# FFN mixing matmul moved from float32 to split float16 operands, with the weight split done in the attention phase

A Trainium2 kernel in raw Bass, reviewed for correctness before it was run.

## The reference

~~~python
import numpy as np
import jax
import jax.numpy as jnp
def _softmax(x, axis=-1):
    return jax.nn.softmax(x, axis=axis)
def _gelu(x):
    return jax.nn.gelu(x, approximate=True)
def _silu(x):
    return jax.nn.silu(x)
def _sigmoid(x):
    return jax.nn.sigmoid(x)
def _layernorm(x, axis=-1, eps=1e-05):
    m = jnp.mean(x, axis=axis, keepdims=True)
    v = jnp.var(x, axis=axis, keepdims=True)
    return (x - m) / jnp.sqrt(v + eps)
def _scatter_add(tgt, idx, src, axis=0):
    return tgt.at[idx].add(src)
def _segment_sum(src, seg, n):
    return jax.ops.segment_sum(src, seg, n)
kernel_name = 'mk_sandwich_d1_jaxref_r2_2c6d74'
def setup_inputs(seed: int=0):
    np.random.seed(seed)
    _w = jnp.asarray
    def _L0_attn_setup():
        import jax, jax.numpy as jnp
        import numpy as np
        NUM_HEADS = 16
        key = jax.random.key(seed)
        ks = jax.random.split(key, 9)
        B, S, D = (2, 1024, 1024)
        scale = 1.0 / np.sqrt(D).astype(np.float32)
        x = jax.random.normal(ks[0], (B, S, D), jnp.float32)
        wq = jax.random.normal(ks[1], (D, D), jnp.float32) * scale
        wk = jax.random.normal(ks[2], (D, D), jnp.float32) * scale
        wv = jax.random.normal(ks[3], (D, D), jnp.float32) * scale
        wo = jax.random.normal(ks[4], (D, D), jnp.float32) * scale
        bq = jax.random.normal(ks[5], (D,), jnp.float32) * 0.02
        bk = jax.random.normal(ks[6], (D,), jnp.float32) * 0.02
        bv = jax.random.normal(ks[7], (D,), jnp.float32) * 0.02
        bo = jax.random.normal(ks[8], (D,), jnp.float32) * 0.02
        return {'x': x, 'wq': wq, 'bq': bq, 'wk': wk, 'bk': bk, 'wv': wv, 'bv': bv, 'wo': wo, 'bo': bo}
    _L0_attn_in = _L0_attn_setup()
    def _L0_ffn_setup():
        import jax, jax.numpy as jnp
        import numpy as np
        B, T, D = (4, 512, 1024)
        N, S, H = (8, 8, 8)
        ETA = 1.0
        key = jax.random.key(seed)
        ks = jax.random.split(key, 9)
        return {'x': jax.random.normal(ks[0], (B, T, D), jnp.float32), 'select_weight': jax.random.normal(ks[1], (N, D, S), jnp.float32) / D, 'select_mean_diff': jax.random.normal(ks[2], (N, D), jnp.float32) / D, 'imp_center': jax.random.normal(ks[3], (N,), jnp.float32), 'imp_slope': jax.random.normal(ks[4], (N,), jnp.float32) * 5.0, 'lora_update': jax.random.normal(ks[5], (N, D, H), jnp.float32) * 0.02, 'lora_degen': jax.random.normal(ks[6], (N, D, H), jnp.float32) * 0.02, 'bias_w': jax.random.normal(ks[7], (N, D), jnp.float32) * 0.02, 'debias_w': jax.random.normal(ks[8], (N, D), jnp.float32) * 0.02}
    _L0_ffn_in = _L0_ffn_setup()
    _d = {'L0_attn_x': _L0_attn_in['x'], 'L0_attn_wq': _L0_attn_in['wq'], 'L0_attn_bq': _L0_attn_in['bq'], 'L0_attn_wk': _L0_attn_in['wk'], 'L0_attn_bk': _L0_attn_in['bk'], 'L0_attn_wv': _L0_attn_in['wv'], 'L0_attn_bv': _L0_attn_in['bv'], 'L0_attn_wo': _L0_attn_in['wo'], 'L0_attn_bo': _L0_attn_in['bo'], 'L0_ffn_select_weight': _L0_ffn_in['select_weight'], 'L0_ffn_select_mean_diff': _L0_ffn_in['select_mean_diff'], 'L0_ffn_imp_center': _L0_ffn_in['imp_center'], 'L0_ffn_imp_slope': _L0_ffn_in['imp_slope'], 'L0_ffn_lora_update': _L0_ffn_in['lora_update'], 'L0_ffn_lora_degen': _L0_ffn_in['lora_degen'], 'L0_ffn_bias_w': _L0_ffn_in['bias_w'], 'L0_ffn_debias_w': _L0_ffn_in['debias_w']}
    _x0 = _d['L0_attn_x']
    _d['L0_attn_x'] = jax.random.normal(jax.random.fold_in(jax.random.key(seed), 1), (2, 2048, 1024), dtype=_x0.dtype)
    del _x0
    return _d
def reference(L0_attn_x, L0_attn_wq, L0_attn_bq, L0_attn_wk, L0_attn_bk, L0_attn_wv, L0_attn_bv, L0_attn_wo, L0_attn_bo, L0_ffn_select_weight, L0_ffn_select_mean_diff, L0_ffn_imp_center, L0_ffn_imp_slope, L0_ffn_lora_update, L0_ffn_lora_degen, L0_ffn_bias_w, L0_ffn_debias_w):
    def _L0_attn_ref(x, wq, bq, wk, bk, wv, bv, wo, bo):
        import jax, jax.numpy as jnp
        import numpy as np
        NUM_HEADS = 16
        B, S, D = x.shape
        H = NUM_HEADS
        hd = D // H
        inv_sqrt_hd = jnp.float32(1.0 / np.sqrt(hd))
        q = (x @ wq.T + bq).reshape(B, S, H, hd)
        k = (x @ wk.T + bk).reshape(B, S, H, hd)
        v = (x @ wv.T + bv).reshape(B, S, H, hd)
        scores = jnp.einsum('bqhd,bkhd->bhqk', q, k) * inv_sqrt_hd
        causal = jnp.triu(jnp.ones((S, S), dtype=bool), k=1)
        scores = jnp.where(causal[None, None, :, :], -jnp.inf, scores)
        probs = jax.nn.softmax(scores, axis=-1)
        attn = jnp.einsum('bhqk,bkhd->bqhd', probs, v).reshape(B, S, D)
        return attn @ wo.T + bo
    def _L0_ffn_ref(x, select_weight, select_mean_diff, imp_center, imp_slope, lora_update, lora_degen, bias_w, debias_w):
        import jax, jax.numpy as jnp
        import numpy as np
        B, T, D = (4, 512, 1024)
        N, S, H = (8, 8, 8)
        ETA = 1.0
        x_diff = x[:, None, :, :] - select_mean_diff[None, :, None, :]
        x_diff = x_diff / jnp.linalg.norm(x_diff, axis=3, keepdims=True)
        cont = jnp.einsum('nds,bntd->bnts', select_weight, x_diff) ** 2
        score = cont.sum(axis=-1)
        gate = jax.nn.sigmoid(imp_slope[None, :, None] * (score - imp_center[None, :, None]))
        sel_scale = gate.max(axis=1)[..., None]
        sel_idx = gate.argmax(axis=1)
        debias = jnp.take(debias_w, sel_idx, axis=0)
        bias = jnp.take(bias_w, sel_idx, axis=0)
        upd = jnp.take(lora_update, sel_idx, axis=0)
        dgn = jnp.take(lora_degen, sel_idx, axis=0)
        x_debias = x - debias
        mod_x = jnp.einsum('btdh,btd->bth', upd, x_debias)
        degen_up = jnp.einsum('btdh,bth->btd', dgn, mod_x)
        mod_x_bias = ETA * (bias + degen_up)
        return (1.0 - sel_scale) * x + sel_scale * mod_x_bias
    x = L0_attn_x
    x = x + _layernorm(_L0_attn_ref(_layernorm(x, axis=-1), L0_attn_wq, L0_attn_bq, L0_attn_wk, L0_attn_bk, L0_attn_wv, L0_attn_bv, L0_attn_wo, L0_attn_bo), axis=-1)
    x = x + _layernorm(_L0_ffn_ref(_layernorm(x, axis=-1), L0_ffn_select_weight, L0_ffn_select_mean_diff, L0_ffn_imp_center, L0_ffn_imp_slope, L0_ffn_lora_update, L0_ffn_lora_degen, L0_ffn_bias_w, L0_ffn_debias_w), axis=-1)
    return x
_drawn_inputs = setup_inputs
def setup_inputs(seed=0):
    import zlib
    import numpy as np
    out = dict(_drawn_inputs(seed))
    spreads = {}
    factors = {'L0_attn_bq': 4.513, 'L0_attn_bk': 8.0, 'L0_ffn_debias_w': 5.239}
    for name, (base, spread) in spreads.items():
        noise = np.random.default_rng([zlib.crc32(name.encode()), seed]).standard_normal(out[name].shape)
        drawn = base * np.exp(spread * noise) if base else spread * noise
        out[name] = jnp.asarray(drawn.astype(out[name].dtype))
    for name, factor in factors.items():
        out[name] = (out[name] * factor).astype(out[name].dtype)
    return out
~~~

## The kernel before

This version passed the check below.

Parts that the change does not touch are left out, as marked.

~~~python
import math
from contextlib import ExitStack
import concourse.bass as bass
from concourse import mybir
ALU = mybir.AluOpType
ACT = mybir.ActivationFunctionType
F32 = mybir.dt.float32
F16 = mybir.dt.float16
BF16 = mybir.dt.bfloat16
AX_X = mybir.AxisListType.X
P = 128
B, S, D, H = 2, 2048, 1024, 16
HD = D // H
BH = B * H
KT = D // P
EPS = 1e-5
TOK = 512
SUB = TOK // P
NC = S // TOK
QT = S // P
N_EXP, N_SEL, N_LOW = 8, 8, 8
FF = N_EXP * N_SEL + N_EXP * N_LOW + N_EXP
MIX = N_EXP * N_LOW + N_EXP
X_SCALE, W_SCALE, QKV_SCALE, P_SCALE = 2.0 ** 4, 2.0 ** 8, 2.0 ** 3, 2.0 ** 8
LOG_P_SCALE = math.log(P_SCALE)
MAX_SCALE = 2.0 ** 5
PROJ_UNSCALE = QKV_SCALE / (X_SCALE * W_SCALE)
SOFTMAX_SCALE = HD ** -0.5 / QKV_SCALE ** 2
OUT_UNSCALE = 1.0 / (QKV_SCALE * W_SCALE)
def project_phase(nc, x, w_qkv, b_cols, b_v, ident_in, q_scratch, k_scratch, v_scratch):
    with ExitStack() as ctx:
        sb = lambda name, shape, dt: ctx.enter_context(nc.sbuf_tensor(name, shape, dt))
        psum = lambda name, shape: ctx.enter_context(nc.psum_tensor(name, shape, F32))
        sem = lambda name: ctx.enter_context(nc.semaphore(name))
        NT = B * NC
        N_QK = 2 * D // P
        N_V = SUB * D // 512
        WRING = 3
        QK_BANKS = 4
# ... lines 40 to 101 left out
        def _(sp):
# ... lines 103 to 105 left out
            load_tokens(x_view[0, 0])
            sp.dma_start(ident[:], ident_in).then_inc(consts_loaded, 16)
            sp.dma_start(bias_cols[:], b_cols).then_inc(consts_loaded, 16)
            sp.dma_start(bv_row[:], b_v.partition_broadcast(P)).then_inc(consts_loaded, 16)
# ... lines 110 to 139 left out
        def _(pool):
            nc.gpsimd.memset(eps[:], EPS).then_inc(set_done, 1)
            nc.gpsimd.memset(minus_half[:], -0.5).then_inc(set_done, 1)
            pool.wait_ge(set_done, 2)
            for i in range(4):
                pool.sem_inc(qk_stored[i], 16)
# ... lines 146 to 159 left out
        def _(dve):
# ... lines 161 to 171 left out
            def norm_apply(n):
# ... lines 173 to 175 left out
                for s in range(SUB):
                    nc.vector.tensor_scalar(x_norm[:, s, :], x_in[:, s, :], moments[:, s, 0:1], rstd[:, s:s + 1],
                                            ALU.subtract, ALU.mult).then_inc(x_norm_done, 1)
            def xt_low(n, b, k):
                dve.wait_ge(xt_hi_done, KT * n + k + 1)
                nc.vector.scalar_tensor_tensor(xt_lo[:, b, k, :], tr_ps[k % 2][:], X_SCALE, xt_hi[:, b, k, :],
                                               ALU.mult, ALU.subtract).then_inc(xt_lo_done, 1)
            def split_weight(m, k):
                n = m * KT + k
                dve.wait_ge(w_hi_done, n + 1)
                nc.vector.scalar_tensor_tensor(w_lo[:, m, k, :], w_raw[:, n % WRING, :], W_SCALE, w_hi[:, m, k, :],
                                               ALU.mult, ALU.subtract).then_inc(w_lo_done, 1)
            def step(n, c, b, first, last):
                if first:
# ... lines 190 to 232 left out
        def _(act):
            def xt_high(n, b, k):
                act.wait_ge(tr_done, KT * n + k + 1)
                nc.scalar.activation(xt_hi[:, b, k, :], tr_ps[k % 2][:], ACT.Copy, scale=X_SCALE).then_inc(
                    xt_hi_done, 1)
            def split_weight(m, k):
                n = m * KT + k
                act.wait_ge(w_loaded[n % WRING], 16 * (n // WRING + 1))
                nc.scalar.activation(w_hi[:, m, k, :], w_raw[:, n % WRING, :], ACT.Copy, scale=W_SCALE).then_inc(
                    w_hi_done, 1)
            def step(n, c, b, first, last):
# ... lines 244 to 248 left out
                for j in range(N_QK):
# ... lines 250 to 255 left out
                    nc.scalar.activation(qk_full[:, j % 4, :], qk_ps[j % 4][:], ACT.Identity,
                                         bias=bias_scaled[:, j:j + 1], scale=PROJ_UNSCALE).then_inc(qk_full_done, 1)
                    nc.scalar.activation(qk_split[:, j % 4, 0, :], qk_ps[j % 4][:], ACT.Identity,
                                         bias=bias_scaled[:, j:j + 1], scale=PROJ_UNSCALE).then_inc(qk_hi_done, 1)
                    if not last and j >= KT:
                        xt_high(n + 1, 1 - b, j - KT)
# ... lines 262 to 272 left out
        def _(pe):
# ... lines 274 to 285 left out
            def step(n, c, b, first, last):
                if first:
# ... lines 288 to 291 left out
                    for k in range(KT):
                        pe.wait_ge(xt_lo_done, k + 1)
                        pe.wait_ge(w_lo_done, k + 1)
                        for j in range(QK_BANKS):
                            mm = qk_products(j, b, k)
                            if k == KT - 1:
                                mm.then_inc(qk_ps_done, 1)
                        if k + 2 < KT:
                            transposes(0, k + 2)
                else:
                    pe.wait_ge(xt_lo_done, KT * n + KT)
                for j in range(QK_BANKS if first else 0, N_QK):
# ... lines 304 to 306 left out
                    for k in range(KT):
                        mm = qk_products(j, b, k)
                    mm.then_inc(qk_ps_done, 1)
                    if not last and j >= KT:
                        if j == KT:
# ... lines 312 to 315 left out
                for j in range(N_V):
# ... lines 317 to 319 left out
                    for k in range(KT):
# ... lines 321 to 324 left out
                        mm = nc.tensor.matmul(v_ps[j % 2][:], xt_hi[:, b, k, toks], w_hi[:, 2, k, cols], start=False,
                                              stop=(k == KT - 1))
                    mm.then_inc(v_ps_done, 1)
            tiles(pe, step)
GQ = 4
N_GROUPS = QT // GQ
BANK = 512
BANKS = []
# ... lines 333 to 337 left out
NB = len(BANKS)
NU = NB // 2
FIRST_BANK = [min(b for b in range(NB) if BANKS[b][0][0] == g) for g in range(N_GROUPS)]
LAST_BANK = [max(b for b in range(NB) if BANKS[b][0][0] == g) for g in range(N_GROUPS)]
UNIT_COLS = [(BANKS[2 * u][0][3] if len(BANKS[2 * u]) == 1 else 0,
              BANK + sum((GQ * g + GQ - t) * P for g, _, t, _ in BANKS[2 * u + 1])) for u in range(NU)]
CHUNKS = [(t, k, min(GQ, t + 1 - k)) for t in range(QT) for k in range(0, t + 1, GQ)]
N_CHUNKS = len(CHUNKS)
LAST_CHUNK = [max(i for i in range(N_CHUNKS) if CHUNKS[i][0] // GQ == g) for g in range(N_GROUPS)]
ROW_LAG = 4
ITEMS = []
# ... lines 349 to 355 left out
ITEMS_BEFORE = ITEMS[:ITEMS.index(("row", 1)) + 1]
BESIDE_FIRST = beside_units([(*item, 0) for item in ITEMS[len(ITEMS_BEFORE):]] + [(*item, 1) for item in ITEMS])
BESIDE = beside_units([(*item, 1) for item in ITEMS])
MAX_BANKS = 3
CUT = [lo + (hi - lo) * 6 // 8 // P * P for lo, hi in UNIT_COLS]
MAX_LOADS, REST_LOADS = 4, 3
SLOTS = 3
assert all(FIRST_BANK[i] // 2 > u for u, kind, i, n in BESIDE_FIRST if kind == "row" and n == 0)
WO_RING = 4
P_SLOTS = 6
LAG = 4
LOW_LAG = 3
OUTPUT_UNIT = [(b + 1) // 2 + LAG - 1 for b in LAST_BANK]
def attend_phase(nc, q_scratch, k_scratch, v_scratch, o_scratch, mask_in, fin):
    with ExitStack() as ctx:
        sb = lambda name, shape, dt: ctx.enter_context(nc.sbuf_tensor(name, shape, dt))
        psum = lambda name, shape: ctx.enter_context(nc.psum_tensor(name, shape, F32))
        sem = lambda name: ctx.enter_context(nc.semaphore(name))
# ... lines 374 to 395 left out
        consts_loaded = sem("consts_loaded_b")
        max_loaded = [sem(f"max_loaded{i}") for i in slots]
        rest_loaded = [sem(f"rest_loaded{i}") for i in slots]
        set_done = sem("set_done_b")
        rows_set = [sem(f"rows_set{i}") for i in slots]
        fin_loaded = sem("fin_loaded")
        w_loaded = [sem(f"wo_loaded{i}") for i in range(WO_RING)]
        w_hi_done = sem("wo_hi_done")
        w_lo_done = sem("wo_lo_done")
        chunk_ps_done = sem("chunk_ps_done")
        chunk_done = sem("chunk_done")
        group_max_done = sem("group_max_done")
        max_cols_done = sem("max_cols_done")
        row_ps_done = sem("row_ps_done")
# ... lines 410 to 424 left out
                head(3 * i + 3, 0, i + 1, False, False)
            head(BH - 1, 1, BH // SLOTS, False, True)
        def items(u, first, last):
            return [] if last else [item for unit, *item in (BESIDE_FIRST if first else BESIDE) if unit == u]
        def max_bank(kind, i, slot):
            return max_ps[(len(ITEMS) * slot + ITEMS.index((kind, i))) % MAX_BANKS]
        SETS, ROWS = 5, 4
        block = ctx.enter_context(nc.Block())
        @block.sync
        def _(sp):
            sp.dma_start(fin["ident"][:], fin["ident_in"]).then_inc(consts_loaded, 16)
            sp.dma_start(mask[:], mask_in).then_inc(consts_loaded, 16)
            def load(n, slot):
# ... lines 438 to 441 left out
                for part, rows in enumerate(halves):
                    sp.dma_start(by_feature(q_hi2, rows), q_part(0)).then_inc(max_loaded[slot], 16)
                    sp.dma_start(by_feature(k_both, rows), k_part(part)).then_inc(max_loaded[slot], 16)
                sp.dma_start(by_feature(q_lo_max, halves[0]), q_part(1)).then_inc(rest_loaded[slot], 16)
                sp.dma_start(by_feature(k_hi_one, halves[0]), k_part(0)).then_inc(rest_loaded[slot], 16)
                sp.dma_start(v_one[slot][:, :, :, 0:HD], v_scratch[n].rearrange("p t (l f) -> p t l f", l=2)).then_inc(
                    rest_loaded[slot], 16)
# ... lines 449 to 453 left out
            for tile, source in fin["loads"]:
                sp.dma_start(tile, source).then_inc(fin_loaded, 16)
            for k in range(WO_RING):
                sp.dma_start(fin["w_raw"][:, k, :], fin["w_view"][k]).then_inc(w_loaded[k], 16)
            store(0, 0)
            load(SLOTS, 0)
# ... lines 460 to 463 left out
            for n in range(BH - 4, BH - 1):
                store(n, n % SLOTS)
                if n + SLOTS < BH:
                    load(n + SLOTS, n % SLOTS)
            for slot in slots:
                sp.wait_ge(o_stored[slot], 16 * (len(range(slot, H, SLOTS)) + 1))
            sp.dma_start(fin["o_in0"][:].rearrange("p (h f) -> p h f", f=HD), fin["o_view"][0, 0]).then_inc(fin_loaded, 16)
            for k in range(WO_RING, KT):
                sp.wait_ge(w_lo_done, k - WO_RING + 1)
                sp.dma_start(fin["w_raw"][:, k % WO_RING, :], fin["w_view"][k]).then_inc(w_loaded[k % WO_RING], 16)
            store(BH - 1, (BH - 1) % SLOTS)
            sp.wait_ge(fin_loaded, 16 * (len(fin["loads"]) + 1))
            for slot in slots:
                sp.wait_ge(o_stored[slot], 16 * (len(range(slot, BH, SLOTS)) + 1))
        @block.tensor
        def _(pe):
            def bank_free(kind, i, n):
                at = ITEMS.index((kind, i)) - MAX_BANKS
# ... lines 482 to 489 left out
            def chunk_scores(i, n, slot, use):
# ... lines 491 to 499 left out
                if diagonal:
                    mm = nc.tensor.matmul(bank[:, w - P:w], ident_bf[:], mask[:], start=False, stop=True)
                mm.then_inc(chunk_ps_done, 1)
            def max_row(g, n, slot):
                pe.wait_ge(max_cols_done, N_GROUPS * n + g + 1)
                bank_free("row", g, n)
                for b in range(GQ):
                    mm = nc.tensor.matmul(max_bank("row", g, slot)[0:HD + 1, b * P:(b + 1) * P], max_cols[:, b, :], ident_f16[:],
                                          start=True, stop=True)
                mm.then_inc(row_ps_done, 1)
            def scores(u, n, slot, use):
                if u == 0:
                    pe.wait_ge(rows_set[slot], ROWS)
                    pe.wait_ge(rest_loaded[slot], 16 * REST_LOADS * use + 16 * REST_LOADS)
                if not isinstance(n, int) or NU * n + u >= 2:
                    pe.wait_ge(exp_done, NU * n + u - 1)
                for b in (2 * u, 2 * u + 1):
                    if b in FIRST_BANK:
                        pe.wait_ge(row_done, N_GROUPS * n + BANKS[b][0][0] + 1)
                    for g, kb, t, at in BANKS[b]:
# ... lines 520 to 526 left out
                        if kb == t:
                            mm = nc.tensor.matmul(dst[:, 0:P], mask[:], ident_bf[:], start=False, stop=True)
                mm.then_inc(st_done, 1)
            def times_v(b, n, slot):
                u = b // 2
# ... lines 532 to 539 left out
                for g, kb, t0, at in BANKS[b]:
                    at += b % 2 * BANK
                    for t in range(t0, GQ * g + GQ):
# ... lines 543 to 546 left out
                        mm = nc.tensor.matmul(dst, p_hi[u % P_SLOTS][:, rows], v_one[slot][:, kb, 0, 0:HD + 1], start=False,
                                              stop=(b == LAST_BANK[g] and t == GQ * g + GQ - 1))
                mm.then_inc(pv_done, 1)
            def maxima(kind, i, n, slot, use):
                if kind == "chunk":
# ... lines 552 to 581 left out
            pe.wait_ge(consts_loaded, 32)
            pe.wait_ge(set_done, SETS)
            for kind, i in ITEMS_BEFORE:
                maxima(kind, i, 0, 0, 0)
            heads(pe, head)
        @block.vector
        def _(dve):
            nc.vector.memset(max_cols[:], 0.0).then_inc(set_done, 1)
            nc.vector.memset(zeros[:], 0.0).then_inc(set_done, 1)
            nc.vector.memset(exp_bias[:], LOG_P_SCALE).then_inc(set_done, 1)
            for i in slots:
                nc.vector.memset(v_one[i][:, :, 0, HD:HD + 1], 1.0).then_inc(rows_set[i], 1)
                nc.vector.memset(v_one[i][:, :, 1, HD:HD + 1], 0.0).then_inc(rows_set[i], 1)
            dve.wait_ge(consts_loaded, 32)
            nc.vector.tensor_copy(ident_bf[:], fin["ident"][:]).then_inc(set_done, 1)
            nc.vector.tensor_copy(ident_f16[:], fin["ident"][:]).then_inc(set_done, 1)
            dve.wait_ge(set_done, SETS)
            def maxima(i, n, slot):
                t, k0, blocks = CHUNKS[i]
# ... lines 601 to 604 left out
                if i == LAST_CHUNK[g]:
# ... lines 606 to 611 left out
                    nc.vector.tensor_scalar(max_cols[:, :, HD], group_max[:, g, :], -1.0 / MAX_SCALE, None,
                                            ALU.mult).then_inc(max_cols_done, 1)
            def low_last(u, n):
                cols = slice(CUT[u], UNIT_COLS[u][1])
                dve.wait_ge(hi_done, NU * n + u + 1)
                nc.vector.tensor_tensor(p_lo[u % P_SLOTS][:, cols], probs[u % P_SLOTS][:, cols], p_hi[u % P_SLOTS][:, cols],
                                        ALU.subtract).then_inc(lo1_done, 1)
            def output(g, n, slot, use):
                dve.wait_ge(pv_done, NB * n + LAST_BANK[g] + 1)
# ... lines 621 to 624 left out
                nc.vector.tensor_tensor(o_head[slot][:, GQ * g:GQ * g + GQ, :], o_ps[:, :, 0:HD],
                                        inv_sum[:].unsqueeze(2).broadcast_to([P, GQ, HD]), ALU.mult).then_inc(o_done, 1)
            def split_weight(k, part):
                if part == 0:
                    dve.wait_ge(w_loaded[k % WO_RING], 16 * (k // WO_RING + 1))
                    nc.vector.tensor_scalar(fin["w_hi"][:, k, :], fin["w_raw"][:, k % WO_RING, :], W_SCALE, None, ALU.mult).then_inc(
                        w_hi_done, 1)
                else:
                    dve.wait_ge(w_hi_done, k + 1)
                    nc.vector.scalar_tensor_tensor(fin["w_lo"][:, k, :], fin["w_raw"][:, k % WO_RING, :], W_SCALE, fin["w_hi"][:, k, :],
                                                   ALU.mult, ALU.subtract).then_inc(w_lo_done, 1)
            def head(n, slot, use, first, last):
                for u in range(NU):
                    if u >= LOW_LAG:
                        low_last(u - LOW_LAG, n)
                    elif not first:
                        low_last(u - LOW_LAG + NU, n - 1)
                    some = [(i, ahead) for kind, i, ahead in items(u, first, last) if kind == "chunk"]
# ... lines 643 to 648 left out
                            output(g, n - 1, (slot + 2) % SLOTS, use - (slot == 0))
                    for i, ahead in some[-1:]:
                        maxima(i, n + ahead, (slot + ahead) % SLOTS)
                    if last and u < 2 * KT:
                        split_weight(u // 2, u % 2)
                if last:
                    for u in range(NU - LOW_LAG, NU):
                        low_last(u, n)
                    output(N_GROUPS - 1, n, slot, use)
            for kind, i in ITEMS_BEFORE:
                if kind == "chunk":
                    maxima(i, 0, 0)
            heads(dve, head)
        @block.scalar
        def _(act):
            act.wait_ge(set_done, SETS)
            def max_row(g, n, slot):
                act.wait_ge(row_ps_done, N_GROUPS * n + g + 1)
                nc.scalar.activation(q_lo_max[slot][HD:HD + 1, g * BANK:(g + 1) * BANK], max_bank("row", g, slot)[HD:HD + 1, :],
                                     ACT.Copy).then_inc(row_done, 1)
            def exponentials(u, n):
# ... lines 670 to 674 left out
                nc.scalar.activation(probs[u % P_SLOTS][:, cols], st_ps[u % 2][:, cols], ACT.Exp, bias=exp_bias[:],
                                     scale=SOFTMAX_SCALE).then_inc(exp_done, 1)
            def high(u, n):
                act.wait_ge(exp_done, NU * n + u + 1)
# ... lines 679 to 696 left out
            for slot in slots:
                act.wait_ge(rows_set[slot], ROWS)
            for kind, g in ITEMS_BEFORE:
                if kind == "row":
# ... lines 701 to 703 left out
        def _(pool):
# ... lines 705 to 709 left out
            def low_first(u, n):
                pool.wait_ge(hi_done, NU * n + u + 1)
                cols = slice(UNIT_COLS[u][0], CUT[u])
                nc.gpsimd.tensor_tensor(p_lo[u % P_SLOTS][:, cols], probs[u % P_SLOTS][:, cols], p_hi[u % P_SLOTS][:, cols],
                                        ALU.subtract).then_inc(lo0_done, 1)
            def head(n, slot, use, first, last):
                for u in range(NU):
                    low_first(u, n)
            heads(pool, head)
def finish_inputs(nc, ctx, x, o_scratch, wo, b_o, ident_in, ffn_in, ffn_probe, ffn_mix, own_in, rank_in, center, slope):
    sb = lambda name, shape, dt: ctx.enter_context(nc.sbuf_tensor(name, shape, dt))
    fin = dict(
        ident=sb("ident_bc", [P, P], F32),
        w_raw=sb("wo_raw", [P, WO_RING, D], F32),
        w_hi=sb("wo_hi", [P, KT, D], F16),
        w_lo=sb("wo_lo", [P, KT, D], F16),
        bo_row=sb("bo_row", [P, D], F32),
        ffn_w=sb("ffn_w", [P, KT, FF], F32),
        probe=sb("probe", [P, KT, 2 * N_EXP], F32),
        mix_w=sb("mix_w", [MIX, D], F32),
        own=sb("own", [2 * N_EXP, FF], F32),
        rank=sb("rank", [P, N_EXP], F32),
        center_row=sb("center_row", [P, N_EXP], F32),
        slope_row=sb("slope_row", [P, N_EXP], F32),
        o_in0=sb("o_in0", [P, D], F32),
        x_in0=sb("x_in_c0", [P, D], F32),
        ident_in=ident_in,
        w_view=wo.rearrange("(k p) o -> k p o", p=P),
        x_view=x.rearrange("(b t p) d -> b t p d", b=B, t=QT),
        o_view=o_scratch.rearrange("(b h) p (t f) -> b t p h f", b=B, f=HD))
    fin["loads"] = [(fin["bo_row"][:], b_o.partition_broadcast(P)),
                 (fin["ffn_w"][:], ffn_in.rearrange("(k p) o -> p k o", p=P)),
                 (fin["probe"][:], ffn_probe.rearrange("(k p) o -> p k o", p=P)),
                 (fin["mix_w"][:], ffn_mix), (fin["own"][:], own_in), (fin["rank"][:], rank_in),
                 (fin["center_row"][:], center.partition_broadcast(P)), (fin["slope_row"][:], slope.partition_broadcast(P)),
                 (fin["x_in0"][:], fin["x_view"][0, 0])]
    return fin
def finish_phase(nc, fin, out):
    with ExitStack() as ctx:
        sb = lambda name, shape, dt: ctx.enter_context(nc.sbuf_tensor(name, shape, dt))
        psum = lambda name, shape: ctx.enter_context(nc.psum_tensor(name, shape, F32))
        sem = lambda name: ctx.enter_context(nc.semaphore(name))
        NT = B * QT
        HALF = 512
        halves = [slice(0, HALF), slice(HALF, D)]
        SEL, LOW, DIF = slice(0, 64), slice(64, 128), slice(128, 136)
        ident, w_hi, w_lo, bo_row = fin["ident"], fin["w_hi"], fin["w_lo"], fin["bo_row"]
        ffn_w, probe, mix_w, own, rank = fin["ffn_w"], fin["probe"], fin["mix_w"], fin["own"], fin["rank"]
        center_row, slope_row = fin["center_row"], fin["slope_row"]
        ones = sb("ones", [2 * N_EXP, P], F32)
        own_dots = sb("own_dots", [2 * N_EXP, FF], F32)
        offsets = sb("offsets", [P, FF], F32)
        eps = sb("eps_c", [P, 1], F32)
        minus_half = sb("minus_half_c", [P, 1], F32)
# ... lines 764 to 780 left out
        neg_mean = sb("neg_mean", [P, 3], F32)
        shift = sb("shift", [P, 3], F32)
        dots = sb("dots", [P, 2 * 64], F32)
        dots2 = sb("dots2", [P, 64], F32)
        select = sb("select", [P, 10, N_EXP], F32)
        sel_scale = [sb(f"sel_scale{i}", [P, 1], F32) for i in range(2)]
        sel_rest = [sb(f"sel_rest{i}", [P, 1], F32) for i in range(2)]
        top_rank = sb("top_rank", [P, 1], F32)
        mix = sb("mix", [P, MIX], F32)
        mix_t = sb("mix_t", [MIX, P], F32)
        ot_ps = [psum(f"ot_ps{i}", [P, HALF]) for i in range(2)]
        proj_ps = [psum(f"proj_ps{i}", [P, HALF]) for i in range(2)]
        ffn_ps = [psum(f"ffn_ps{i}", [P, HALF]) for i in range(2)]
        dots_ps = psum("dots_ps", [P, FF])
        mix_ps = psum("mix_ps", [MIX, P])
        set_done = sem("set_done_c")
        ones_done = sem("ones_done")
        own_ps_done = sem("own_ps_done")
        own_done = sem("own_done")
        offsets_ps_done = sem("offsets_ps_done")
        offsets_done = sem("offsets_done")
        tile_loaded = [sem(f"tile_loaded{i}") for i in range(4)]
        ot_ps_done = sem("ot_ps_done")
# ... lines 804 to 845 left out
        def _(sp):
            def load(m, t, r):
                sp.dma_start(o_in[r][:].rearrange("p (h f) -> p h f", f=HD), o_view[r % 2, t]).then_inc(
                    tile_loaded[r], 16)
                sp.dma_start(x_in[r][:], x_view[r % 2, t]).then_inc(tile_loaded[r], 16)
# ... lines 851 to 865 left out
        def _(pe):
# ... lines 867 to 875 left out
            def project(m, r, h):
# ... lines 877 to 880 left out
                for k in range(KT):
# ... lines 882 to 885 left out
                    mm = nc.tensor.matmul(proj_ps[h][:], ot_hi[r % 2][:, k, :], w_hi[:, k, halves[h]], start=False,
                                          stop=(k == KT - 1))
                mm.then_inc(proj_done, 1)
            def transpose_x2(m, r):
                pe.wait_ge(x2_done, m + 1)
                for h in range(2):
                    if h == 0 and (not isinstance(m, int) or m > 1):
                        pe.wait_ge(mixed_done, 2 * m - 2)
                    for k in range(4):
                        at = slice((4 * h + k) * P, (4 * h + k + 1) * P)
                        tr = nc.tensor.transpose(ffn_ps[h][:, k * P:(k + 1) * P], x2[r][:, at], ident[:])
                    tr.then_inc(x2t_ps_done, 1)
            def ffn_dots(m):
# ... lines 899 to 901 left out
                if not isinstance(m, int) or m > 0:
                    pe.wait_ge(mix_done, m)
                for k in range(KT):
                    mm = nc.tensor.matmul(dots_ps[:], x2t[:, k, :], ffn_w[:, k, :], start=(k == 0),
                                          stop=(k == KT - 1))
                mm.then_inc(dots_ps_done, 1)
            def mix_transpose(m):
                pe.wait_ge(mix_done, m + 1)
                nc.tensor.transpose(mix_ps[:], mix[:], ident[:]).then_inc(mix_ps_done, 1)
            def ffn_mix_out(m):
                pe.wait_ge(mix_t_done, m + 1)
                for h in range(2):
                    nc.tensor.matmul(ffn_ps[h][:], mix_t[:], mix_w[:, halves[h]], start=True, stop=True).then_inc(
                        ffn_done, 1)
            def step(m, t, r, has):
                if has(-2):
                    transpose_x2(m - 2, (r + 2) % 4)
                if has(-3):
                    mix_transpose(m - 3)
                if has(0) and not has(-1):
# ... lines 922 to 932 left out
            transpose_attention(0, 0)
            for k in range(KT):
                mm = nc.tensor.matmul(dots_ps[0:2 * N_EXP, :], probe[:, k, :], ffn_w[:, k, :], start=(k == 0),
                                      stop=(k == KT - 1))
            mm.then_inc(own_ps_done, 1)
            pe.wait_ge(own_done, 1)
            pe.wait_ge(ones_done, 1)
            nc.tensor.matmul(dots_ps[:], ones[:], own_dots[:], start=True, stop=True).then_inc(offsets_ps_done, 1)
            tiles(pe, step)
        @block.vector
        def _(dve):
            nc.vector.memset(ones[:], 1.0).then_inc(ones_done, 1)
            def attention_low(m, r):
                for h in range(2):
                    dve.wait_ge(ot_hi_done, 2 * m + 1 + h)
                    nc.vector.tensor_tensor(ot_lo[r % 2][:, 4 * h:4 * h + 4, :].rearrange("p k n -> p (k n)"), ot_ps[h][:],
                                            ot_hi[r % 2][:, 4 * h:4 * h + 4, :].rearrange("p k n -> p (k n)"),
                                            ALU.subtract).then_inc(ot_lo_done, 1)
            def norm_stats(which, m, tile):
                for h in range(2):
# ... lines 953 to 958 left out
            def attention_out(m, r, h):
                dve.wait_ge(proj_done, 2 * m + 1 + h)
                nc.vector.scalar_tensor_tensor(attn[r % 2][:, halves[h]], proj_ps[h][:], OUT_UNSCALE,
                                               bo_row[:, halves[h]], ALU.mult, ALU.add).then_inc(attn_done, 1)
            def attention_stats(m, r):
                dve.wait_ge(attn_done, 2 * m + 2)
                norm_stats(0, m, attn[r % 2])
            def x1_stats(m, r):
                dve.wait_ge(x1_done, m + 1)
                norm_stats(1, m, x1[r])
            GATE_STEPS = 16
            def gates(m, r):
                count = [0]
                def step(op):
                    count[0] += 1
                    op.then_inc(gate_step, 1)
                def settled():
                    dve.wait_ge(gate_step, GATE_STEPS * m + count[0])
                num, dist, inv, score, off, logit, gate1, gate, first, chosen = (select[:, i, :] for i in range(10))
                dve.wait_ge(dots_ps_done, m + 1)
# ... lines 979 to 991 left out
                settled()
                nc.vector.tensor_tensor(logit, off, slope_row[:], ALU.mult).then_inc(logit_done, 1)
                dve.wait_ge(gate_exp_done, m + 1)
                step(nc.vector.tensor_scalar(gate1, gate1, 1.0, None, ALU.add))
                settled()
                step(nc.vector.reciprocal(gate, gate1))
                settled()
                if not isinstance(m, int) or m >= 2:
                    dve.wait_ge(y_done, m - 1)
                    dve.wait_ge(mixed_done, 2 * m - 2)
                step(nc.vector.tensor_reduce(sel_scale[r % 2][:], gate, AX_X, ALU.max))
                settled()
                step(nc.vector.tensor_scalar(sel_rest[r % 2][:], sel_scale[r % 2][:], -1.0, 1.0, ALU.mult, ALU.add))
                step(nc.vector.scalar_tensor_tensor(first, gate, sel_scale[r % 2][:], rank[:], ALU.is_equal, ALU.mult))
                settled()
                step(nc.vector.tensor_reduce(top_rank[:], first, AX_X, ALU.max))
                settled()
                if not isinstance(m, int) or m >= 1:
                    dve.wait_ge(mix_ps_done, m)
                step(nc.vector.tensor_scalar(mix[:, 64:MIX], rank[:], top_rank[:], None, ALU.is_equal))
                step(nc.vector.tensor_scalar(chosen, rank[:], top_rank[:], None, ALU.is_equal))
                settled()
                assert count[0] == GATE_STEPS, count
                nc.vector.tensor_tensor(mix[:, 0:64].rearrange("p (n h) -> p n h", n=N_EXP),
                                        dots[:, LOW].rearrange("p (n h) -> p n h", n=N_EXP),
                                        chosen.unsqueeze(2).broadcast_to([P, N_EXP, N_LOW]), ALU.mult).then_inc(
                    mix_done, 1)
            def ffn_out(m, r):
                dve.wait_ge(mixed_done, 2 * m + 2)
                nc.vector.scalar_tensor_tensor(y[r % 2][:], x2[r][:], sel_rest[r % 2][:], mixed[r % 2][:], ALU.mult,
                                               ALU.add).then_inc(y_done, 1)
                dve.wait_ge(y_done, m + 1)
                norm_stats(2, m, y[r % 2])
# ... lines 1025 to 1039 left out
            dve.wait_ge(own_ps_done, 1)
            nc.vector.tensor_tensor(own_dots[:], dots_ps[0:2 * N_EXP, :], own[:], ALU.mult).then_inc(own_done, 1)
            dve.wait_ge(offsets_ps_done, 1)
            nc.vector.tensor_copy(offsets[:], dots_ps[:]).then_inc(offsets_done, 1)
# ... lines 1044 to 1046 left out
        def _(act):
# ... lines 1048 to 1054 left out
            def attention_norm(m, r):
                act.wait_ge(shift_done[0], m + 1)
                nc.scalar.activation(attn[r % 2][:], attn[r % 2][:], ACT.Identity, bias=shift[:, 0:1],
                                     scale=rstd[:, 0:1]).then_inc(attn_norm_done, 1)
            def x2_norm(m, r):
                act.wait_ge(shift_done[1], m + 1)
                nc.scalar.activation(x2[r][:], x1[r][:], ACT.Identity, bias=shift[:, 1:2],
                                     scale=rstd[:, 1:2]).then_inc(x2_done, 1)
            def x2_square(m, r):
                act.wait_ge(x2_done, m + 1)
# ... lines 1065 to 1072 left out
            def gate_exp(m):
                act.wait_ge(logit_done, m + 1)
                nc.scalar.activation(select[:, 6, :], select[:, 5, :], ACT.Exp, scale=-1.0).then_inc(gate_exp_done, 1)
            def mix_transposed(m):
                act.wait_ge(mix_ps_done, m + 1)
                if not isinstance(m, int) or m >= 1:
                    act.wait_ge(ffn_done, 2 * m)
                nc.scalar.activation(mix_t[:], mix_ps[:], ACT.Copy).then_inc(mix_t_done, 1)
            def ffn_gated(m, r):
                for h in range(2):
                    act.wait_ge(ffn_done, 2 * m + 1 + h)
                    if h == 0 and (not isinstance(m, int) or m >= 2):
                        act.wait_ge(y_done, m - 1)
                    nc.scalar.activation(mixed[r % 2][:, halves[h]], ffn_ps[h][:], ACT.Copy,
                                         scale=sel_scale[r % 2][:]).then_inc(mixed_done, 1)
            def ffn_norm(m, r):
                act.wait_ge(shift_done[2], m + 1)
                nc.scalar.activation(y[r % 2][:], y[r % 2][:], ACT.Identity, bias=shift[:, 2:3],
                                     scale=rstd[:, 2:3]).then_inc(y_norm_done, 1)
            def step(m, t, r, has):
                if has(-2):
# ... lines 1094 to 1113 left out
        def _(pool):
            nc.gpsimd.memset(eps[:], EPS).then_inc(set_done, 1)
            nc.gpsimd.memset(minus_half[:], -0.5).then_inc(set_done, 1)
            pool.wait_ge(set_done, 2)
            for i in range(2):
                pool.sem_inc(stored[i], 16)
            pool.sem_inc(tile_loaded[0], 32)
            def norm_scale(which, m):
                pool.wait_ge(moments_done[which], m + 1)
                w = slice(which, which + 1)
                nc.gpsimd.tensor_tensor(var_eps[:, w], moments[:, which, 1:2], eps[:], ALU.add).then_inc(
                    var_done[which], 1)
                nc.gpsimd.tensor_scalar(neg_mean[:, w], moments[:, which, 0:1], -1.0, None, ALU.mult).then_inc(
                    var_done[which], 1)
                pool.wait_ge(var_done[which], 2 * m + 2)
                nc.gpsimd.tensor_tensor(rstd[:, w], var_eps[:, w], minus_half[:], ALU.pow).then_inc(
                    rstd_done[which], 1)
                pool.wait_ge(rstd_done[which], m + 1)
                nc.gpsimd.tensor_tensor(shift[:, w], neg_mean[:, w], rstd[:, w], ALU.mult).then_inc(
                    shift_done[which], 1)
            def residual(m, r):
# ... lines 1135 to 1153 left out
def attention_ffn(nc, x, w_qkv, b_cols, b_v, w_o, b_o, ffn_in, ffn_probe, ffn_mix, center, slope, ident, mask, own, rank,
                  out):
    q_scratch = nc.dram_tensor("q_scratch", (NC, BH, HD, 2, TOK), F16, kind="Internal").ap()
    k_scratch = nc.dram_tensor("k_scratch", (NC, BH, HD, 2, TOK), F16, kind="Internal").ap()
    v_scratch = nc.dram_tensor("v_scratch", (BH, P, QT, 2 * HD), F16, kind="Internal").ap()
    o_scratch = nc.dram_tensor("o_scratch", (BH, P, QT * HD), F32, kind="Internal").ap()
# ... lines 1160 to 1164 left out
def kernel(L0_attn_x, L0_attn_wq, L0_attn_bq, L0_attn_wk, L0_attn_bk, L0_attn_wv, L0_attn_bv, L0_attn_wo, L0_attn_bo,
# ... lines 1166 to 1195 left out
    for name, array in arrays.items():
        array = np.ascontiguousarray(array)
        given[f"in_{name}"] = array
        aps.append(nc.dram_tensor(f"in_{name}", array.shape, mybir.dt.from_np(array.dtype), kind="ExternalInput").ap())
    aps.append(nc.dram_tensor("out", (B * S, D), F32, kind="ExternalOutput").ap())
# ... lines 1201 to 1204 left out
~~~

## The change

The FFN's second product, which mixes the low-rank activations and the selected bias row back to the model width, ran as one float32 matmul per half. It becomes two float16 matmuls over a full 128-row contraction. The first pairs the high and low parts of the activations with the high weights. The second pairs the high activations with the low weights and a one-hot with both parts of the bias. The weights are scaled by `W_SCALE` and split once by VectorE at the end of the attention phase, and the gate scale absorbs `1.0 / W_SCALE`.

~~~diff
--- before.py
+++ after.py
@@ -19,9 +19,10 @@
 NC = S // TOK
 QT = S // P
 N_EXP, N_SEL, N_LOW = 8, 8, 8
 FF = N_EXP * N_SEL + N_EXP * N_LOW + N_EXP
-MIX = N_EXP * N_LOW + N_EXP
+LOWS = N_EXP * N_LOW
+BIAS_HI, BIAS_LO = LOWS, LOWS + 32
 X_SCALE, W_SCALE, QKV_SCALE, P_SCALE = 2.0 ** 4, 2.0 ** 8, 2.0 ** 3, 2.0 ** 8
 LOG_P_SCALE = math.log(P_SCALE)
 MAX_SCALE = 2.0 ** 5
 PROJ_UNSCALE = QKV_SCALE / (X_SCALE * W_SCALE)
@@ -398,9 +399,11 @@
         rest_loaded = [sem(f"rest_loaded{i}") for i in slots]
         set_done = sem("set_done_b")
         rows_set = [sem(f"rows_set{i}") for i in slots]
         fin_loaded = sem("fin_loaded")
+        tile0_loaded = sem("tile0_loaded")
         w_loaded = [sem(f"wo_loaded{i}") for i in range(WO_RING)]
+        mix_hi_done = sem("mix_hi_done")
         w_hi_done = sem("wo_hi_done")
         w_lo_done = sem("wo_lo_done")
         chunk_ps_done = sem("chunk_ps_done")
         chunk_done = sem("chunk_done")
@@ -427,9 +430,9 @@
         def items(u, first, last):
             return [] if last else [item for unit, *item in (BESIDE_FIRST if first else BESIDE) if unit == u]
         def max_bank(kind, i, slot):
             return max_ps[(len(ITEMS) * slot + ITEMS.index((kind, i))) % MAX_BANKS]
-        SETS, ROWS = 5, 4
+        SETS, ROWS = 6, 4
         block = ctx.enter_context(nc.Block())
         @block.sync
         def _(sp):
             sp.dma_start(fin["ident"][:], fin["ident_in"]).then_inc(consts_loaded, 16)
@@ -466,14 +469,15 @@
                 if n + SLOTS < BH:
                     load(n + SLOTS, n % SLOTS)
             for slot in slots:
                 sp.wait_ge(o_stored[slot], 16 * (len(range(slot, H, SLOTS)) + 1))
-            sp.dma_start(fin["o_in0"][:].rearrange("p (h f) -> p h f", f=HD), fin["o_view"][0, 0]).then_inc(fin_loaded, 16)
+            sp.dma_start(fin["o_in0"][:].rearrange("p (h f) -> p h f", f=HD), fin["o_view"][0, 0]).then_inc(
+                tile0_loaded, 16)
             for k in range(WO_RING, KT):
                 sp.wait_ge(w_lo_done, k - WO_RING + 1)
                 sp.dma_start(fin["w_raw"][:, k % WO_RING, :], fin["w_view"][k]).then_inc(w_loaded[k % WO_RING], 16)
             store(BH - 1, (BH - 1) % SLOTS)
-            sp.wait_ge(fin_loaded, 16 * (len(fin["loads"]) + 1))
+            sp.wait_ge(tile0_loaded, 16)
             for slot in slots:
                 sp.wait_ge(o_stored[slot], 16 * (len(range(slot, BH, SLOTS)) + 1))
         @block.tensor
         def _(pe):
@@ -585,8 +589,9 @@
                 maxima(kind, i, 0, 0, 0)
             heads(pe, head)
         @block.vector
         def _(dve):
+            nc.vector.memset(fin["mix_w2"][:], 0.0).then_inc(set_done, 1)
             nc.vector.memset(max_cols[:], 0.0).then_inc(set_done, 1)
             nc.vector.memset(zeros[:], 0.0).then_inc(set_done, 1)
             nc.vector.memset(exp_bias[:], LOG_P_SCALE).then_inc(set_done, 1)
             for i in slots:
@@ -632,8 +637,21 @@
                 else:
                     dve.wait_ge(w_hi_done, k + 1)
                     nc.vector.scalar_tensor_tensor(fin["w_lo"][:, k, :], fin["w_raw"][:, k % WO_RING, :], W_SCALE, fin["w_hi"][:, k, :],
                                                    ALU.mult, ALU.subtract).then_inc(w_lo_done, 1)
+            def split_mix_weights():
+                hi, lo = slice(BIAS_HI, BIAS_HI + N_EXP), slice(BIAS_LO, BIAS_LO + N_EXP)
+                dve.wait_ge(fin_loaded, 16 * len(fin["loads"]))
+                scaled = lambda to, rows, raw: nc.vector.tensor_scalar(to[rows], raw[rows], W_SCALE, None, ALU.mult).then_inc(
+                    mix_hi_done, 1)
+                scaled(fin["mix_w1"], slice(0, P), fin["degen"])
+                scaled(fin["mix_w2"], hi, fin["bias"])
+                scaled(fin["bias_hi"], lo, fin["bias"])
+                dve.wait_ge(mix_hi_done, 3)
+                nc.vector.scalar_tensor_tensor(fin["mix_w2"][0:LOWS], fin["degen"][0:LOWS], W_SCALE, fin["mix_w1"][0:LOWS],
+                                               ALU.mult, ALU.subtract)
+                nc.vector.scalar_tensor_tensor(fin["mix_w2"][lo], fin["bias"][lo], W_SCALE, fin["bias_hi"][lo], ALU.mult,
+                                               ALU.subtract)
             def head(n, slot, use, first, last):
                 for u in range(NU):
                     if u >= LOW_LAG:
                         low_last(u - LOW_LAG, n)
@@ -651,8 +669,9 @@
                         maxima(i, n + ahead, (slot + ahead) % SLOTS)
                     if last and u < 2 * KT:
                         split_weight(u // 2, u % 2)
                 if last:
+                    split_mix_weights()
                     for u in range(NU - LOW_LAG, NU):
                         low_last(u, n)
                     output(N_GROUPS - 1, n, slot, use)
             for kind, i in ITEMS_BEFORE:
@@ -725,9 +744,13 @@
         w_lo=sb("wo_lo", [P, KT, D], F16),
         bo_row=sb("bo_row", [P, D], F32),
         ffn_w=sb("ffn_w", [P, KT, FF], F32),
         probe=sb("probe", [P, KT, 2 * N_EXP], F32),
-        mix_w=sb("mix_w", [MIX, D], F32),
+        degen=sb("degen", [P, D], F32),
+        bias=sb("bias", [P, D], F32),
+        bias_hi=sb("bias_hi", [P, D], F16),
+        mix_w1=sb("mix_w1", [P, D], F16),
+        mix_w2=sb("mix_w2", [P, D], F16),
         own=sb("own", [2 * N_EXP, FF], F32),
         rank=sb("rank", [P, N_EXP], F32),
         center_row=sb("center_row", [P, N_EXP], F32),
         slope_row=sb("slope_row", [P, N_EXP], F32),
@@ -739,9 +762,11 @@
         o_view=o_scratch.rearrange("(b h) p (t f) -> b t p h f", b=B, f=HD))
     fin["loads"] = [(fin["bo_row"][:], b_o.partition_broadcast(P)),
                  (fin["ffn_w"][:], ffn_in.rearrange("(k p) o -> p k o", p=P)),
                  (fin["probe"][:], ffn_probe.rearrange("(k p) o -> p k o", p=P)),
-                 (fin["mix_w"][:], ffn_mix), (fin["own"][:], own_in), (fin["rank"][:], rank_in),
+                 (fin["degen"][0:LOWS], ffn_mix[0:LOWS]), (fin["degen"][LOWS:P], ffn_mix[0:LOWS]),
+                 (fin["bias"][BIAS_HI:BIAS_HI + N_EXP], ffn_mix[LOWS:]), (fin["bias"][BIAS_LO:BIAS_LO + N_EXP], ffn_mix[LOWS:]),
+                 (fin["own"][:], own_in), (fin["rank"][:], rank_in),
                  (fin["center_row"][:], center.partition_broadcast(P)), (fin["slope_row"][:], slope.partition_broadcast(P)),
                  (fin["x_in0"][:], fin["x_view"][0, 0])]
     return fin
 def finish_phase(nc, fin, out):
@@ -753,9 +778,9 @@
         HALF = 512
         halves = [slice(0, HALF), slice(HALF, D)]
         SEL, LOW, DIF = slice(0, 64), slice(64, 128), slice(128, 136)
         ident, w_hi, w_lo, bo_row = fin["ident"], fin["w_hi"], fin["w_lo"], fin["bo_row"]
-        ffn_w, probe, mix_w, own, rank = fin["ffn_w"], fin["probe"], fin["mix_w"], fin["own"], fin["rank"]
+        ffn_w, probe, own, rank = fin["ffn_w"], fin["probe"], fin["own"], fin["rank"]
         center_row, slope_row = fin["center_row"], fin["slope_row"]
         ones = sb("ones", [2 * N_EXP, P], F32)
         own_dots = sb("own_dots", [2 * N_EXP, FF], F32)
         offsets = sb("offsets", [P, FF], F32)
@@ -783,19 +808,22 @@
         dots = sb("dots", [P, 2 * 64], F32)
         dots2 = sb("dots2", [P, 64], F32)
         select = sb("select", [P, 10, N_EXP], F32)
         sel_scale = [sb(f"sel_scale{i}", [P, 1], F32) for i in range(2)]
+        sel_out = [sb(f"sel_out{i}", [P, 1], F32) for i in range(2)]
         sel_rest = [sb(f"sel_rest{i}", [P, 1], F32) for i in range(2)]
         top_rank = sb("top_rank", [P, 1], F32)
-        mix = sb("mix", [P, MIX], F32)
-        mix_t = sb("mix_t", [MIX, P], F32)
+        ident16 = sb("ident16_c", [P, P], F16)
+        low_rank = sb("low_rank", [P, LOWS], F32)
+        mix = sb("mix", [P, 2 * P], F16)
+        mix_t = sb("mix_t", [P, 2 * P], F16)
         ot_ps = [psum(f"ot_ps{i}", [P, HALF]) for i in range(2)]
         proj_ps = [psum(f"proj_ps{i}", [P, HALF]) for i in range(2)]
         ffn_ps = [psum(f"ffn_ps{i}", [P, HALF]) for i in range(2)]
         dots_ps = psum("dots_ps", [P, FF])
-        mix_ps = psum("mix_ps", [MIX, P])
+        mix_ps = psum("mix_ps", [P, 2 * P])
         set_done = sem("set_done_c")
-        ones_done = sem("ones_done")
+        fill_done = sem("fill_done")
         own_ps_done = sem("own_ps_done")
         own_done = sem("own_done")
         offsets_ps_done = sem("offsets_ps_done")
         offsets_done = sem("offsets_done")
@@ -906,14 +934,18 @@
                                           stop=(k == KT - 1))
                 mm.then_inc(dots_ps_done, 1)
             def mix_transpose(m):
                 pe.wait_ge(mix_done, m + 1)
-                nc.tensor.transpose(mix_ps[:], mix[:], ident[:]).then_inc(mix_ps_done, 1)
+                for i in range(2):
+                    block = slice(i * P, (i + 1) * P)
+                    mm = nc.tensor.matmul(mix_ps[:, block], mix[:, block], ident16[:], start=True, stop=True)
+                mm.then_inc(mix_ps_done, 1)
             def ffn_mix_out(m):
                 pe.wait_ge(mix_t_done, m + 1)
                 for h in range(2):
-                    nc.tensor.matmul(ffn_ps[h][:], mix_t[:], mix_w[:, halves[h]], start=True, stop=True).then_inc(
-                        ffn_done, 1)
+                    nc.tensor.matmul(ffn_ps[h][:], mix_t[:, 0:P], fin["mix_w1"][:, halves[h]], start=True, stop=False)
+                    nc.tensor.matmul(ffn_ps[h][:], mix_t[:, P:2 * P], fin["mix_w2"][:, halves[h]], start=False,
+                                     stop=True).then_inc(ffn_done, 1)
             def step(m, t, r, has):
                 if has(-2):
                     transpose_x2(m - 2, (r + 2) % 4)
                 if has(-3):
@@ -935,14 +967,17 @@
                 mm = nc.tensor.matmul(dots_ps[0:2 * N_EXP, :], probe[:, k, :], ffn_w[:, k, :], start=(k == 0),
                                       stop=(k == KT - 1))
             mm.then_inc(own_ps_done, 1)
             pe.wait_ge(own_done, 1)
-            pe.wait_ge(ones_done, 1)
+            pe.wait_ge(fill_done, 3)
             nc.tensor.matmul(dots_ps[:], ones[:], own_dots[:], start=True, stop=True).then_inc(offsets_ps_done, 1)
             tiles(pe, step)
         @block.vector
         def _(dve):
-            nc.vector.memset(ones[:], 1.0).then_inc(ones_done, 1)
+            nc.vector.memset(ones[:], 1.0).then_inc(fill_done, 1)
+            nc.vector.memset(mix[:], 0.0).then_inc(fill_done, 1)
+            nc.vector.tensor_copy(ident16[:], ident[:]).then_inc(fill_done, 1)
+            dve.wait_ge(fill_done, 3)
             def attention_low(m, r):
                 for h in range(2):
                     dve.wait_ge(ot_hi_done, 2 * m + 1 + h)
                     nc.vector.tensor_tensor(ot_lo[r % 2][:, 4 * h:4 * h + 4, :].rearrange("p k n -> p (k n)"), ot_ps[h][:],
@@ -965,9 +1000,9 @@
                 norm_stats(0, m, attn[r % 2])
             def x1_stats(m, r):
                 dve.wait_ge(x1_done, m + 1)
                 norm_stats(1, m, x1[r])
-            GATE_STEPS = 16
+            GATE_STEPS = 19
             def gates(m, r):
                 count = [0]
                 def step(op):
                     count[0] += 1
@@ -1000,23 +1035,30 @@
                     dve.wait_ge(y_done, m - 1)
                     dve.wait_ge(mixed_done, 2 * m - 2)
                 step(nc.vector.tensor_reduce(sel_scale[r % 2][:], gate, AX_X, ALU.max))
                 settled()
+                step(nc.vector.tensor_scalar(sel_out[r % 2][:], sel_scale[r % 2][:], 1.0 / W_SCALE, None, ALU.mult))
                 step(nc.vector.tensor_scalar(sel_rest[r % 2][:], sel_scale[r % 2][:], -1.0, 1.0, ALU.mult, ALU.add))
                 step(nc.vector.scalar_tensor_tensor(first, gate, sel_scale[r % 2][:], rank[:], ALU.is_equal, ALU.mult))
                 settled()
                 step(nc.vector.tensor_reduce(top_rank[:], first, AX_X, ALU.max))
                 settled()
                 if not isinstance(m, int) or m >= 1:
                     dve.wait_ge(mix_ps_done, m)
-                step(nc.vector.tensor_scalar(mix[:, 64:MIX], rank[:], top_rank[:], None, ALU.is_equal))
+                bias_ones = mix[:, P + BIAS_HI:2 * P].rearrange("p (a n) -> p a n", a=2)[:, :, 0:N_EXP]
+                step(nc.vector.tensor_scalar(bias_ones, rank[:].unsqueeze(1).broadcast_to([P, 2, N_EXP]), top_rank[:], None,
+                                             ALU.is_equal))
                 step(nc.vector.tensor_scalar(chosen, rank[:], top_rank[:], None, ALU.is_equal))
                 settled()
+                step(nc.vector.tensor_tensor(low_rank[:].rearrange("p (n h) -> p n h", n=N_EXP),
+                                             dots[:, LOW].rearrange("p (n h) -> p n h", n=N_EXP),
+                                             chosen.unsqueeze(2).broadcast_to([P, N_EXP, N_LOW]), ALU.mult))
+                settled()
+                low_hi = mix[:].rearrange("p (a n) -> p a n", a=2)[:, :, 0:LOWS]
+                step(nc.vector.tensor_copy(low_hi, low_rank[:].unsqueeze(1).broadcast_to([P, 2, LOWS])))
+                settled()
                 assert count[0] == GATE_STEPS, count
-                nc.vector.tensor_tensor(mix[:, 0:64].rearrange("p (n h) -> p n h", n=N_EXP),
-                                        dots[:, LOW].rearrange("p (n h) -> p n h", n=N_EXP),
-                                        chosen.unsqueeze(2).broadcast_to([P, N_EXP, N_LOW]), ALU.mult).then_inc(
-                    mix_done, 1)
+                nc.vector.tensor_tensor(mix[:, LOWS:P], low_rank[:], mix[:, 0:LOWS], ALU.subtract).then_inc(mix_done, 1)
             def ffn_out(m, r):
                 dve.wait_ge(mixed_done, 2 * m + 2)
                 nc.vector.scalar_tensor_tensor(y[r % 2][:], x2[r][:], sel_rest[r % 2][:], mixed[r % 2][:], ALU.mult,
                                                ALU.add).then_inc(y_done, 1)
@@ -1083,9 +1125,9 @@
                     act.wait_ge(ffn_done, 2 * m + 1 + h)
                     if h == 0 and (not isinstance(m, int) or m >= 2):
                         act.wait_ge(y_done, m - 1)
                     nc.scalar.activation(mixed[r % 2][:, halves[h]], ffn_ps[h][:], ACT.Copy,
-                                         scale=sel_scale[r % 2][:]).then_inc(mixed_done, 1)
+                                         scale=sel_out[r % 2][:]).then_inc(mixed_done, 1)
             def ffn_norm(m, r):
                 act.wait_ge(shift_done[2], m + 1)
                 nc.scalar.activation(y[r % 2][:], y[r % 2][:], ACT.Identity, bias=shift[:, 2:3],
                                      scale=rstd[:, 2:3]).then_inc(y_norm_done, 1)
~~~

## The check

The check is the build for the chip, then a run in the instruction-level simulator with its race detector on. The run must end, and the outputs must be finite and agree with the reference within bounds. The ways it can end:

A. it passes
B. a data race: two accesses to the same memory (SBUF, PSUM or DRAM) that nothing orders, a PSUM bank conflict among them
C. a semaphore race: a wait that different increments can meet, or an increment or clear that is not ordered with a wait and can change what the wait sees
D. deadlock or hang: instructions wait on each other for ever, whether the build finds the cycle, the simulator stops, or the run times out
E. NaN or inf turns up in an output or on the way
F. wrong values: finite, but they differ from the reference by more than the check allows
G. a read of memory that was never written or still holds another tile's data, or an access out of bounds
H. the build refuses the kernel: no space, an operand or instruction that the hardware rules do not allow, or a check of the builder such as low-precision accumulation
I. the chip stops the program with an error

## The review, before the run

**Layout.** `mix` has 256 columns.
- Columns 0:64 and 128:192 hold the rounded low-rank values, and 64:128 hold the remainder.
- `bias_ones` starts at column 192, is split into two runs of 32, and writes 192:200 and 224:232. These match weight rows 64:72 (`BIAS_HI`) and 96:104 (`BIAS_LO`).
- Every other column is zero from `memset(mix[:], 0.0)`. Rows 72:96 and 104:128 of `mix_w2` are zero from its memset.
- `mix_w1` repeats the high weights in rows 0:64 and 64:128, so both `degen` loads are needed and present.
- The sum is hi·hi + lo·hi + hi·lo + bias. Only lo·lo is dropped.

**Uninitialised reads.** `bias` is loaded only in rows 64:72 and 96:104, and only those are read. `bias_hi` is written and read only in 96:104. Closed.

**Weight split in the attention phase.**
- `fin["loads"]` now has 12 entries. VectorE waits for `16 * len(fin["loads"])` = 192, the semaphore's whole total, since `o_in0` moved to `tile0_loaded`.
- SyncE issues these loads before `store(0, 0)`, so the wait cannot deadlock.
- `mix_hi_done` gets three increments and its wait is 3.
- The two `scalar_tensor_tensor` remainders have no `then_inc`. Their reader is TensorE in the next phase, past the block's end. For `w_lo` at k = 4..7, too, no wait asks `w_lo_done` for more than 4, and the reader is past the block's end.
- The `mix_w2` memset is ordered by `dve.wait_ge(set_done, SETS)`. Counting gives three old memsets, one new memset and two copies, which is 6.
- Each of these instructions has both SBUF inputs at the same start partition (0 or 96).

**Loads no longer awaited by SyncE.** VectorE's full `fin_loaded` wait and the block's end cover them. SyncE still waits for `tile0_loaded` at 16.

**Gate steps.** Three steps are added (`sel_out`, `low_rank`, the high copy), so 16 becomes 19, and the assertion checks it. The final subtraction follows `settled()`, so `mix_done` implies every column is written.

**Reuse over tiles.**
- `mix`: writes for tile m follow `dve.wait_ge(mix_ps_done, m)`, which is raised on the second of the two matmuls that read it.
- `low_rank`: its last reader raises `mix_done`, and the same `mix_ps_done` wait covers that transitively.
- `mix_t`: ScalarE waits for `ffn_done` at 2m. Each half still raises it once, on its second matmul.
- `sel_out[r % 2]`: written after `mixed_done` reaches 2m − 2, when tile m − 2 has been scaled. ScalarE's read follows through `mix_done`, `mix_ps_done`, `mix_t_done` and `ffn_done`.
- `mix_ps`: `ffn_mix_out` waits for `mix_t_done`, so ScalarE has read it before the next transpose.

**Finish-phase constants.** `fill_done` gets 3 and both VectorE and TensorE wait for 3. That covers `ones`, the `mix` memset and `ident16`.

**PSUM.** `mix_ps` is 1 KiB, within one bank. The second `start=True` clears written-bits but not data, as the Trainium skill's PSUM page states. `max_row` already places four such matmuls in one bank. The `ffn_ps` pair uses `start=True, stop=False` then `start=False, stop=True`, with nothing between them.

**Numerics.** Scaled weights are about 0.02 · 256 = 5, with remainders near 1e-3. Low-rank values are around 0.6 or somewhat more, with remainders near 3e-4. Float16 holds both. One-hots are exact, `W_SCALE` is a power of two, and `sel_out` removes it. The gate and arg-max path stays float32.

**Least trusted: SBUF space in the attention phase.**
- The persistent tiles grow by 10 KiB, to about 81.8 kB per partition.
- Six slots of `probs`, `p_hi` and `p_lo` take 49.2 kB. Three head slots at about 24.6 kB take 73.9 kB. The visible sum is about 204.9 kB.
- The mask, identities, `max_cols` and `zeros` probably add 2 to 3 kB.
- The Trainium skill's SBUF page gives about 208 KiB usable, or 212,992 bytes. It should fit with a few kB spare, but the declarations are hidden.

A second, smaller doubt is a leftover use of `MIX`, `mix_w` or `ones_done` in hidden lines. None is visible.

Chances: A 86, B 4, C 1, D 1, E 1, F 2, G 1, H 4, I 0.

Forecast: A

## The result

The version passed the check.

## Why

The run settles that the version builds, ends, has no reported race and agrees with the reference. No runs with a part left out are shown, so the slips below are reasoned and not run.

**Load semaphore.** `fin["loads"]` has 12 entries, so `dve.wait_ge(fin_loaded, 16 * len(fin["loads"]))` waits for 192. That is the whole total, because the late `o_in0` load now raises `tile0_loaded`. Had it stayed on `fin_loaded`, the total would be 208. The wait for 192 would then have been one that different increments can meet, those of `o_in0` among them. The Trainium skill's page "DMA: Bandwidth & Descriptors" describes this hazard for transfers in flight on one semaphore.

**Weight split.** The rows of `mix_w2` are written after its memset, because `dve.wait_ge(set_done, SETS)` counts four memsets and two copies. With `SETS` left at 5, the wait could have been met with one of the six still unfinished. The remainders read the rounded weights only after `dve.wait_ge(mix_hi_done, 3)`. The bias is loaded twice, at rows 64:72 and 96:104. Its high part is rounded again at 96:104 in `bias_hi`, so the subtraction stays within one set of partitions.

**Matching columns and rows.** `bias_ones` begins at column 192 and steps by 32, giving columns 192:200 and 224:232. In the second block of 128 these are rows 64:72 and 96:104 of `mix_w2`. All 128 rows enter the contraction, so in each unused place one operand must be zero and the other finite; here both are zeroed. Both memsets supply them, and `pe.wait_ge(fill_done, 3)` orders the one on `mix`. Without them the matmul would read unwritten memory.

**Gate chain.** Nineteen counted steps match `GATE_STEPS = 19`, and the assertion would stop the build otherwise. The last subtraction follows `settled()`, so `mix_done` also vouches for `sel_out`, the one-hots and the high copies.

**Reuse over tiles.** All writes to `mix` and `low_rank` for tile m follow `dve.wait_ge(mix_ps_done, m)`. That semaphore rises once per tile, on the second matmul that reads `mix`. `ffn_done` likewise rises on the second matmul of each half, so ScalarE's wait at `2 * m` protects both blocks of `mix_t`. An increment on the first matmul could have let `mix_t` be overwritten too early. The write of `sel_out[r % 2]` follows `dve.wait_ge(mixed_done, 2 * m - 2)`, after tile m − 2 was scaled.

**Accumulation.** Each half opens with `start=True, stop=False` and closes with `start=False`, with no other matmul between. A `start=True` on the second would have discarded the first product. The two `start=True` matmuls in `mix_ps` use disjoint columns, and neither is added to later.

**Numerics.** Weights near 5 leave remainders near 1e-3, within float16's normal range. Unscaled weights near 0.02 would leave remainders near 5e-6, which are subnormal and lose bits. `sel_out` removes the factor of 256 exactly.

**Not settled.** The output error and the SBUF bytes left over are not printed. The block-end code that orders the two remainder instructions, which carry no `then_inc`, is not printed either.

## On a chip

The two `scalar_tensor_tensor` remainders that write rows 0:64 and 96:104 of `mix_w2` raise no semaphore, so on a chip their visibility to TensorE rests on the block's end waiting for VectorE to complete, or on TensorE's waits for increments of later VectorE instructions, such as `fill_done`. The simulator accepted that ordering; no chip run is shown, nor any timing of two float16 matmuls against one float32 matmul. This rests on the code.

## The review in hindsight

The forecast was right. The deciding step was the counting: 12 loads against 192, six increments against `SETS`, three against `mix_hi_done` and `fill_done`, and 19 gate steps. It then followed the chain `mix_done`, `mix_ps_done`, `mix_t_done`, `ffn_done` to cover `sel_out`, `mix`, `low_rank` and `mix_t`.

It placed the least trust in SBUF space and estimated about 204.9 kB plus 2 to 3 kB against 212,992 bytes. The build accepted the kernel, which closes that doubt; the exact margin remains unknown.

## What to carry to other kernels

When a wait is added for a group of DMA loads, make it the full total of a semaphore that no later load shares unless that load is issued behind that wait or behind another wait for all of those loads; move any other later load to its own semaphore. When a product is split into high and low parts, write out which column meets which row, and check that every unused place in the contraction is zeroed before the first matmul. When one matmul becomes two, check that the completion increment sits on the last one that reads the operands, and that each semaphore still rises as often per trip as its waits assume.
